# A change to a kernel

A Trainium2 kernel in raw Bass. Each change is traced through the code before it is run; then its result is given, and at the end why.

## The inputs

From the reference program:

~~~python
kernel_name = 'mk_gnn_resnorm_d1_gnn_r64_b60282'
_drawn_inputs = setup_inputs
def setup_inputs(seed: int=0):
    np.random.seed(seed)
    _w = jnp.asarray
    def _rec_inputs():
        import jax
        import jax.numpy as jnp
        _gk = jax.random.key(seed)
        x = -0.0002117 + 1 * jax.random.normal(jax.random.fold_in(_gk, 1), (100000, 256), jnp.float32)
        src = jax.random.randint(jax.random.fold_in(_gk, 2), (25000,), 0, 100000, jnp.int32)
        dst = jax.random.randint(jax.random.fold_in(_gk, 3), (25000,), 0, 100000, jnp.int32)
        _o = jnp.argsort(dst, stable=True)
        src = src[_o]
        dst = dst[_o]
        edge_weight = jax.random.uniform(jax.random.fold_in(_gk, 12), (25000,), jnp.float32, 0.0, 0.03125)
        return (x, src, dst, edge_weight)
    x, src, dst, edge_weight = _rec_inputs()
    def _L0_gnn_setup():
        import jax, jax.numpy as jnp
        import numpy as np
        N_NODES = 100000
        N_EDGES = 50000
        D_IN = 256
        N_BLOCKS = 4
        D_OUT = 256
        def _spmm(edge_src, edge_dst, edge_weight, feats, n_nodes):
            msgs = edge_weight[:, None] * feats[edge_src]
            return jax.ops.segment_sum(msgs, edge_dst, num_segments=n_nodes)
        key = jax.random.key(seed)
        ks = jax.random.split(key, 6)
        x = jax.random.normal(ks[0], (N_NODES, D_IN), dtype=jnp.float32)
        edge_src = jax.random.randint(ks[1], (N_EDGES,), 0, N_NODES, dtype=jnp.int32)
        edge_dst = jax.random.randint(ks[2], (N_EDGES,), 0, N_NODES, dtype=jnp.int32)
        edge_weight = jax.random.uniform(ks[3], (N_EDGES,), dtype=jnp.float32) / 32.0
        stdv_w = 1.0 / np.sqrt(D_OUT)
        shared_weight = jax.random.uniform(ks[4], (D_IN * N_BLOCKS, D_OUT), minval=-stdv_w, maxval=stdv_w, dtype=jnp.float32)
        stdv_b = 1.0 / np.sqrt(D_OUT)
        output_bias = jax.random.uniform(ks[5], (D_OUT,), minval=-stdv_b, maxval=stdv_b, dtype=jnp.float32)
        return {'x': x, 'edge_src': edge_src, 'edge_dst': edge_dst, 'edge_weight': edge_weight, 'shared_weight': shared_weight, 'output_bias': output_bias}
    _L0_gnn_all = _L0_gnn_setup()
    _L0_gnn_in = {k: v for k, v in _L0_gnn_all.items() if k in ('shared_weight', 'output_bias')}
    del _L0_gnn_all
    return {'x': x, 'src': src, 'dst': dst, 'edge_weight': edge_weight, 'L0_gnn_shared_weight': _L0_gnn_in['shared_weight'], 'L0_gnn_output_bias': _L0_gnn_in['output_bias']}
def setup_inputs(seed=0):
    import zlib
    import numpy as np
    out = dict(_drawn_inputs(seed))
    spreads = {}
    factors = {'edge_weight': 25.137}
    for name, (base, spread) in spreads.items():
        noise = np.random.default_rng([zlib.crc32(name.encode()), seed]).standard_normal(out[name].shape)
        drawn = base * np.exp(spread * noise) if base else spread * noise
        out[name] = jnp.asarray(drawn.astype(out[name].dtype))
    for name, factor in factors.items():
        out[name] = (out[name] * factor).astype(out[name].dtype)
    return out
~~~

## The kernel

This version passes the check below. Parts that the changes do not touch are left out, as marked.

~~~python
def gnn_program(nc, x, src, dst, edge_weight, weight, bias, out):
    import concourse.bass as bass
    from concourse import mybir
    from contextlib import ExitStack
    f32, i32 = mybir.dt.float32, mybir.dt.int32
    ALU = mybir.AluOpType
    ACT = mybir.ActivationFunctionType
    N, D = x.shape
    E = src.shape[0]
    P = 128
    KC = D // P
    BLOCKS = weight.shape[0] // D
    EPS = 1e-5
    RPP = 4
    UROWS = P * RPP
    UNITS = N // UROWS
    TAIL_ROWS = N - UNITS * UROWS
    TAIL_RPP = 2
    TAIL_P = TAIL_ROWS // TAIL_RPP
    assert TAIL_P * TAIL_RPP == TAIL_ROWS and TAIL_P % 16 == 0
    RING = 3
    BODIES = UNITS // RING
    assert BODIES * RING == UNITS
    EPT = P - 1
    G = 4
    TILES = -(-E // EPT)
    TILES += -TILES % (2 * G)
    GROUPS = TILES // G
    FULL = E // EPT
    REST = E - FULL * EPT
    SLOTS = 2 * P
    assert 0 < REST < EPT and P < FULL < SLOTS - 1 and TILES <= SLOTS
    A_START = 3
    A_END = A_START + GROUPS
    B_START = A_END + 2
    B_GROUPS = BODIES - B_START
    TABLE_OPS = 8
    STEPS = TILES // TABLE_OPS
    LISTED = A_START + STEPS
    assert STEPS * TABLE_OPS == TILES and LISTED + STEPS == A_END
    HALF = TABLE_OPS // 2
    MATCHED = TABLE_OPS // G
    MATCHES = G + 1
    KEYED = FULL + 1
    ABSENT = 1 << 23
    CROWS = TILES * P
    CB = 2 * G
    C_BODIES_MAX = TILES // CB
    C_BODIES_MIN = B_GROUPS * G // CB + 1
    assert B_GROUPS * G % CB == 0
    FIELDS = 4
    v_dram = nc.dram_tensor("v_rows", (CROWS, D), f32).ap()
    list_dram = nc.dram_tensor("packed_edges", (TILES * P, FIELDS), f32).ap()
    c2_list_dram = nc.dram_tensor("c2_list_rows", (CROWS, D), f32).ap()
    keys_out2_dram = nc.dram_tensor("keys_out2", (SLOTS * P,), f32).ap()
    c_dram = [nc.dram_tensor(f"c{n}_rows", (CROWS, D), f32).ap() for n in (1, 2)]
    tail_keys_dram = nc.dram_tensor("tail_keys", (SLOTS, P), f32).ap()
    keys_out_dram = nc.dram_tensor("keys_out", (SLOTS * P,), f32).ap()
    ctx = ExitStack()
    with ctx:
        def sb(name, shape, dt=f32):
            return ctx.enter_context(nc.sbuf_tensor(name, shape, dt))
        def pb(name):
            return ctx.enter_context(nc.psum_tensor(name, [P, 2 * D], f32))
        def sem(name):
            return ctx.enter_context(nc.semaphore(name))
        def sems(name, n):
            return [sem(f"{name}{k}") for k in range(n)]
# ... lines 69 to 86 left out
        ROWS = 2 * G
# ... lines 88 to 104 left out
        tail_node = sb("tail_node", [P, SLOTS], i32)
# ... lines 106 to 131 left out
        tailx_idx = [sb(f"tailx_idx{k}", [P, G], i32) for k in range(2)]
        tailo_idx = [sb(f"tailo_idx{k}", [P, G], i32) for k in range(2)]
# ... lines 134 to 155 left out
        tail_x = [x_ring[0][:, k * D:(k + 1) * D] for k in range(G)]
# ... lines 157 to 159 left out
        co = [o_ring[0][:, k * D:(k + 1) * D] for k in range(G)]
# ... lines 161 to 241 left out
        tailo_staged = sem("tailo_staged")
        tailx_in = sems("tailx_in", G)
# ... lines 244 to 255 left out
        scattered = sems("scattered", G)
        ctx.enter_context(nc.allow_non_contiguous_dma(reason="a few hundred single keys and four-byte table entries"))
        block = ctx.enter_context(nc.Block())
        def until(eng, s, value):
            if not isinstance(value, int) or value > 0:
                eng.wait_ge(s, value)
        def body_count(eng):
            eng.wait_ge(bodies_ready, 1)
            return eng.value_load(more_bodies[0:1, 0:1], min_val=0, max_val=C_BODIES_MAX - C_BODIES_MIN) + C_BODIES_MIN
        def phase_c_tiles(n_bodies):
            return TILES + CB * n_bodies
        PAIRS = 2 * UNITS + 1
        def unit_rows(ap, u):
            return ap[bass.ds(u * UROWS, UROWS), :].rearrange("(p r) d -> p (r d)", r=RPP)
        tail_rows = [ap[UNITS * UROWS:N, :].rearrange("(p r) d -> p (r d)", r=TAIL_RPP) for ap in (x, out)]
        @block.sync
        def _(sp):
            def as_column(ap):
                return ap.rearrange("(t o) -> t o", o=1)
# ... lines 275 to 281 left out
            for table, ap in ((dst_i, dst), (src_i, src), (w_l, edge_weight)):
# ... lines 283 to 285 left out
                sp.dma_start(table[FULL - P:FULL - P + 1, 1, 1:1 + REST],
                             ap[FULL * EPT:E].rearrange("(o c) -> o c", o=1)).then_inc(edges_loaded, 16)
            whole = dst[0:FULL * EPT].rearrange("(t c) -> t c", c=EPT)
            sp.dma_start(dst_i[1:P, 0, 0:1], whole[0:P - 1, EPT - 1:EPT]).then_inc(edges_loaded, 16)
            sp.dma_start(dst_i[0:FULL - P + 1, 1, 0:1], whole[P - 1:FULL, EPT - 1:EPT]).then_inc(edges_loaded, 16)
            sp.dma_start(next_i[:, 0, 0:EPT], whole[0:P, :]).then_inc(edges_loaded, 16)
            sp.dma_start(next_i[0:FULL - P, 1, 0:EPT], whole[P:FULL, :]).then_inc(edges_loaded, 16)
            sp.dma_start(next_i[FULL - P:FULL - P + 1, 1, 0:REST],
                         dst[FULL * EPT:E].rearrange("(o c) -> o c", o=1)).then_inc(edges_loaded, 16)
            sp.dma_start(next_i[:, 0, EPT:P], whole[1:P + 1, 0:1]).then_inc(edges_loaded, 16)
            sp.dma_start(next_i[0:FULL - P - 1, 1, EPT:P], whole[P + 1:FULL, 0:1]).then_inc(edges_loaded, 16)
            sp.dma_start(next_i[FULL - P - 1:FULL - P, 1, EPT:P],
                         as_column(dst[FULL * EPT:FULL * EPT + 1])).then_inc(edges_loaded, 16)
            sp.dma_start(list_dram.rearrange("(p c) f -> p (c f)", p=P), list_blank).then_inc(table_blank, 16)
            def load_unit(u, k):
                sp.wait_ge(xT_psum, 2 * u + 2)
                sp.dma_start(x_ring[k][:, :], unit_rows(x, u + RING)).then_inc(x_loaded[k], 16)
            def store_unit(u, k):
                sp.wait_ge(normed, u + 1)
                sp.dma_start(unit_rows(out, u), o_ring[k][:, :]).then_inc(stored[k], 16)
            def store_half(g, half, table=c_dram[0], before=0):
                sp.wait_ge(sum_copied, G * g + G * before + 2 * half + 2)
                sp.dma_start(table[bass.ds(g * (G * P) + 2 * half * P, 2 * P), :].rearrange("(k p) d -> p k d", p=P),
                             sums[0][:, 2 * half:2 * half + 2, :]).then_inc(halves_stored[half], 16)
            def blank_v(g):
                sp.dma_start(v_dram[bass.ds(g * (G * P), G * P), :].rearrange("(p r) d -> p (r d)", r=G),
                             bias4[:, :]).then_inc(v_blank, 16)
                sp.dma_start(c_dram[1][bass.ds(g * (G * P), G * P), :].rearrange("(p r) d -> p (r d)", r=G),
                             zeros).then_inc(c2_blank, 16)
            def load_keys(g):
                until(sp, keys_loaded, 16 * g)
                sp.dma_start(keys_out[:, bass.ds(g * (G * P), G * P)],
                             keys_out_dram[bass.ds(g * (G * P), G * P)].partition_broadcast(P)).then_inc(keys_loaded, 16)
            def dense_unit(i, k):
                u = RING * i + k
                load_unit(u, k)
                if not isinstance(u, int) or u >= RING:
                    store_unit(u - RING, k)
# ... lines 324 to 336 left out
            def body_a(i, last):
                g = i - A_START
                for k in range(RING):
                    dense_unit(i, k)
                    if k == 0 and not last:
                        load_keys(g + 1)
                    if k == 1:
                        blank_v(g)
                        store_half(g, 0)
                store_half(g, 1)
# ... lines 347 to 350 left out
            def load_keys2(g):
                until(sp, keys2_loaded, 16 * g)
                sp.dma_start(keys_out[:, bass.ds(g * (G * P), G * P)],
                             keys_out2_dram[bass.ds(g * (G * P), G * P)].partition_broadcast(P)).then_inc(keys2_loaded, 16)
# ... lines 355 to 357 left out
            sp.wait_ge(packed_blank, 1)
            rows = list_dram[0:TILES * EPT, :].rearrange("(t c) f -> t c f", c=EPT)
            sp.dma_start(packed[:, 0, 1:P, :], rows[0:P, :, :]).then_inc(packed_loaded, 16)
            sp.dma_start(packed[0:TILES - P, 1, 1:P, :], rows[P:TILES, :, :]).then_inc(packed_loaded, 16)
            sp.dma_start(packed[1:P, 0, 0, 0:1], rows[0:P - 1, EPT - 1, 0:1]).then_inc(packed_loaded, 16)
            sp.dma_start(packed[0:TILES - P, 1, 0, 0:1], rows[P - 1:TILES - 1, EPT - 1, 0:1]).then_inc(packed_loaded, 16)
            sp.dma_start(packed_next[:, 0:1], rows[1:P + 1, 0, 0:1]).then_inc(packed_loaded, 16)
            sp.dma_start(packed_next[0:TILES - P - 1, 1:2], rows[P + 1:TILES, 0, 0:1]).then_inc(packed_loaded, 16)
# ... lines 366 to 375 left out
            def body_b(i, last):
                g = i - B_START
                for k in range(RING):
                    u = RING * i + k
                    if not last:
                        load_unit(u, k)
                    elif k == 0:
# ... lines 383 to 387 left out
                    if k == 1:
                        store_half(g, 0, c2_list_dram, GROUPS)
                store_half(g, 1, c2_list_dram, GROUPS)
            with sp.Fori(B_START, BODIES - 1) as i:
                body_b(i, False)
            body_b(BODIES - 1, True)
            for u in range(UNITS - RING, UNITS):
                store_unit(u, u % RING)
            sp.wait_ge(normed, UNITS + 1)
            sp.dma_start(tail_rows[1], o_ring[0][0:TAIL_P, 0:TAIL_RPP * D]).then_inc(stored[0], 16)
            n_bodies = body_count(sp)
            with sp.Fori(B_GROUPS, 2 * n_bodies - 1) as g:
                load_keys2(g + 1)
                for half in range(2):
                    store_half(g, half, c2_list_dram, GROUPS)
            for half in range(2):
                store_half(2 * n_bodies - 1, half, c2_list_dram, GROUPS)
            for half in range(2):
                sp.wait_ge(halves_stored[half], n_bodies * 32 + 16 * GROUPS)
            def body_c(j):
                for k in range(CB):
                    n = CB * j + k
                    until(sp, t_psum, n - G + 1)
                    sp.dma_start(own_c2[k % G], c2_list_dram[bass.ds(n * P, P), :]).then_inc(own_loaded[k % G], 16)
            body_c(0)
            with sp.Fori(1, n_bodies) as j:
                body_c(j)
            for k in range(G):
                sp.wait_ge(v_scattered[k], n_bodies * (16 * CB // G))
            def body_d(j):
                for k in range(CB):
                    n = CB * j + k
                    until(sp, ta_psum, n - G + 1)
                    sp.dma_start(c1_in[k % G], c_dram[0][bass.ds(n * P, P), :]).then_inc(c1_loaded[k % G], 16)
                    until(sp, cy_copied, n - G + 1)
                    sp.dma_start(v_in[k % G], v_dram[bass.ds(n * P, P), :]).then_inc(v_loaded[k % G], 16)
            body_d(0)
            with sp.Fori(1, TILES // CB) as j:
                body_d(j)
            for k in range(RING):
                sp.wait_ge(stored[k], 16 * (BODIES + (k == 0)))
            for k in range(G):
                sp.wait_ge(scattered[k], 16 * GROUPS)
        @block.gpsimd
        def _(pool):
            pool.memset(ident[:, :], 0.0).then_inc(consts, 1)
            pool.wait_ge(consts, 1)
            pool.affine_select(out=ident[:, :], in_=ident[:, :], compare_op=ALU.not_equal, fill=1.0,
                               base=0, pattern=[[-1, P]], channel_multiplier=1).then_inc(identity_ready, 1)
            pool.iota(place_number, [[1, P]], base=0, channel_multiplier=0,
                      allow_small_or_imprecise_dtypes=True).then_inc(numbers_ready, 1)
            pool.iota(row_r[:, :, :], [[P * P, 2], [1, P]], base=0, channel_multiplier=P,
                      allow_small_or_imprecise_dtypes=True).then_inc(numbers_ready, 1)
            pool.iota(body_starts[:, :], [[CB * EPT, C_BODIES_MAX]], base=0, channel_multiplier=0,
                      allow_small_or_imprecise_dtypes=True).then_inc(numbers_ready, 1)
            pool.memset(ones[:, :], 1.0).then_inc(consts, 1)
            pool.memset(below[:, :], 1.0).then_inc(consts, 1)
            pool.memset(below_tile[:, :, :], 1.0).then_inc(consts, 1)
            pool.wait_ge(consts, 4)
            pool.affine_select(out=below[:, :], in_=below[:, :], compare_op=ALU.is_gt, fill=0.0,
                               base=0, pattern=[[1, P]], channel_multiplier=-1).then_inc(numbers_ready, 1)
            pool.affine_select(out=below_tile[:, :, :], in_=below_tile[:, :, :], compare_op=ALU.is_gt, fill=0.0,
                               base=0, pattern=[[-P, 2], [1, SLOTS]], channel_multiplier=-1).then_inc(numbers_ready, 1)
            nought = pool.alloc_register("nought")
            bound = pool.alloc_register("bound")
            pool.reg_mov(nought, 0)
            def limit(rows):
                pool.reg_add(bound, nought, rows - 1)
            def gather(dest, table, rows, index, s):
                pool.indirect_dma_start(dest, None, table, bass.IndirectOffsetOnAxis(ap=index, axis=0),
                                        bounds_check=bound, oob_is_err=False).then_inc(s, 16)
            def scatter(table, source, index, s):
                pool.indirect_dma_start(table, bass.IndirectOffsetOnAxis(ap=index, axis=0), source, None,
                                        bounds_check=bound, oob_is_err=False).then_inc(s, 16)
            def gather_a(g, k):
                pool.wait_ge(gather_staged, G * g + k + 1)
                limit(N)
                if not isinstance(g, int) or g > 0:
                    pool.wait_ge(summed, G * g - G + k + 1)
                    limit(N)
                gather(rows_in[k][:, :], x[:, :], N, gather_idx[0][:, k:k + 1], gathered[k])
            def gather_b(g, k):
                pool.wait_ge(gather_staged, G * g + (TILES + k + 1))
                limit(CROWS)
                pool.wait_ge(summed, G * g + (TILES - G + k + 1))
                limit(CROWS)
                gather(rows_in[k][:, :], c_dram[0][:, :], CROWS, gather_idx[0][:, k:k + 1], gathered[k])
            def scatter_c2(g, k):
                pool.wait_ge(c2_idx_staged, G * g + k + 1)
                limit(CROWS)
                pool.wait_ge(sum_copied, G * g + (TILES + k + 1))
                limit(CROWS)
                scatter(c_dram[1][:, :], sums[0][:, k, :], tailo_idx[0][:, k:k + 1], c2_scattered[k])
            def group_b(g, last=False):
                for k in range(G):
                    if not last:
                        gather_b(g + 1, k)
                    if k:
                        scatter_c2(g, k - 1)
                scatter_c2(g, G - 1)
# ... lines 488 to 501 left out
            def body_a(i, step):
                for k in range(G):
                    table_ops(i, step, range(MATCHED * k, MATCHED * k + MATCHED))
                    if step != "pack, last":
                        gather_a(i - A_START + 1, k)
# ... lines 507 to 512 left out
            with pool.Fori(A_START + 1, LISTED) as i:
                body_a(i, "look up")
            with pool.Fori(LISTED, A_END - 1) as i:
                body_a(i, "pack")
            body_a(A_END - 1, "pack, last")
            for half in range(2):
                pool.wait_ge(halves_stored[half], 16 * GROUPS)
                limit(CROWS)
            pool.wait_ge(c2_blank, 16 * GROUPS)
            limit(CROWS)
            for k in range(G):
                gather_b(0, k)
            group_b(0)
            with pool.Fori(1, B_GROUPS) as g:
                group_b(g)
            n_bodies = body_count(pool)
            with pool.Fori(B_GROUPS, 2 * n_bodies - 1) as g:
                group_b(g)
            group_b(2 * n_bodies - 1, True)
            for half in range(2):
                pool.wait_ge(halves_stored[half], n_bodies * 32 + 16 * GROUPS)
            for k in range(G):
                pool.wait_ge(c2_scattered[k], n_bodies * 32)
            pool.wait_ge(v_blank, 16 * GROUPS)
            pool.wait_ge(normed, UNITS + 1)
            for k in range(RING):
                pool.wait_ge(stored[k], 16 * (BODIES + (k == 0)))
            C_TILES = phase_c_tiles(n_bodies)
            LAG = 6
            def scatter_v(n, group, late):
                pool.wait_ge(v_copied, n + 1)
                limit(CROWS)
                pool.wait_ge(v_staged, group + 1)
                limit(CROWS)
                scatter(v_dram[:, :], v_out[late % G], tailo_idx[late // G][:, late % G:late % G + 1],
                        v_scattered[late % G])
            def body_c(j):
                for k in range(CB):
                    n = CB * j + k
                    if k % G == 0:
                        pool.wait_ge(gather_staged, C_TILES + (G + k // G + 1) + 2 * j)
                        limit(CROWS)
                    pool.wait_ge(summed, C_TILES + (k - ROWS + 1) + CB * j)
                    limit(CROWS)
                    gather(rows_in[k][:, :], c_dram[1][:, :], CROWS, gather_idx[k // G][:, k % G:k % G + 1],
                           gathered[k])
                    if not isinstance(j, int) or k >= LAG:
                        scatter_v(n - LAG, 2 * j + (k - LAG) // G, (k - LAG) % CB)
            body_c(0)
            with pool.Fori(1, n_bodies) as j:
                body_c(j)
            for k in range(CB - LAG, CB):
                scatter_v(CB * n_bodies - CB + k, 2 * n_bodies - 2 + k // G, k)
            def scatter_out(n, group, late):
                pool.wait_ge(cnormed, n + 1)
                limit(N)
                pool.wait_ge(tailo_staged, group + 1)
                limit(N)
                scatter(out[:, :], co[late % G], tailo_idx[late // G][:, late % G:late % G + 1], scattered[late % G])
            def body_d(j):
                for k in range(CB):
                    n = CB * j + k
                    if k % G == 0:
                        pool.wait_ge(tailx_staged, 2 * j + k // G + 1)
                        limit(N)
                    until(pool, ta_psum, n - G + 1)
                    limit(N)
                    gather(tail_x[k % G], x[:, :], N, tailx_idx[k // G][:, k % G:k % G + 1], tailx_in[k % G])
                    if not isinstance(j, int) or k >= LAG:
                        scatter_out(n - LAG, 2 * j + (k - LAG) // G, (k - LAG) % CB)
            body_d(0)
            with pool.Fori(1, TILES // CB) as j:
                body_d(j)
            for n in range(TILES - LAG, TILES):
                scatter_out(n, n // G, n % CB)
        @block.scalar
        def _(act):
            def copy_xT(p, k, rows=P):
                act.wait_ge(xT_psum, p + 1)
                until(act, y_psum, p - 1)
                view = [t[:, :].rearrange("p (q c) -> p q c", c=P)[:, :, 0:rows] for t in (xT[k % 2], ps_xT[k % 2])]
                act.copy(view[0], view[1]).then_inc(xT_copied, 1)
            def roots(u, slot, rows=P, tiles=RPP):
                act.wait_ge(var_ready, u + 1)
                act.activation(std[slot][0:rows, 0:tiles], mean_var[slot][0:rows, 0:tiles, 1], ACT.Sqrt,
                               bias=eps[0:rows, :]).then_inc(std_ready, 1)
            def normalise(u, slot, turn, half, rows=P):
                if half == 0:
                    act.wait_ge(shift_ready, u + 1)
                    until(act, stored[slot], 16 * turn)
                for r in (2 * half, 2 * half + 1):
                    last = act.activation(o_ring[slot][0:rows, r * D:(r + 1) * D], y_ring[slot][0:rows, r * D:(r + 1) * D],
                                          ACT.Identity, bias=shift[slot][0:rows, r:r + 1],
                                          scale=rstd[slot][0:rows, r:r + 1])
                if half == 1 or rows < P:
                    last.then_inc(normed, 1)
            def await_sum(e, carried):
                if carried:
                    act.wait_ge(carry_ready, e + 2)
                else:
                    act.wait_ge(summed, e + 1)
            def copy_sum(e, k, uses, carried, scatters=None):
                await_sum(e, carried)
                if k % 2 == 0:
                    until(act, halves_stored[k // 2], 16 * uses)
                if scatters is not None:
                    until(act, c2_scattered[k], 16 * scatters)
                act.copy(sums[0][:, k, :], ps_sum[k % 2][:, 0:D]).then_inc(sum_copied, 1)
            def pair(i, k):
                copy_xT(2 * RING * i + k, k % 2)
                unit_steps(i, k)
            def unit_steps(i, k):
                u, slot, half = RING * i + k // 2, k // 2, k % 2
                if half == 0 and (not isinstance(u, int) or u >= 3):
                    normalise(u - 3, slot, i - 1, 1)
                if half == 1 and (not isinstance(u, int) or u >= 1):
                    roots(u - 1, (slot - 1) % RING)
                if half == 1 and (not isinstance(u, int) or u >= 2):
                    normalise(u - 2, (slot - 2) % RING, i - (slot < 2), 0)
            def count_tiles(step, ks):
                for k in ks:
                    last = act.activation(sign_out[k], first_keys, ACT.Sign, scale=-1.0,
                                          bias=source_key[:, bass.ds(TABLE_OPS * step + k, 1)],
                                          accum_out=signs[:, bass.ds(TABLE_OPS * step + k, 1)])
                if ks[-1] == TABLE_OPS - 1:
                    last.then_inc(signs_ready, 1)
# ... lines 639 to 664 left out
            body_a(B_START, False, True)
            with act.Fori(B_START + 1, BODIES) as i:
                body_a(i, False, True)
            copy_xT(2 * UNITS, 0, TAIL_P)
# ... lines 669 to 676 left out
            n_bodies = body_count(act)
            with act.Fori(B_GROUPS, 2 * n_bodies) as g:
                for k in range(G):
                    copy_sum(TILES + G * g + k, k, g + GROUPS, k < G - 1, g)
            for half in range(2):
                act.wait_ge(halves_stored[half], n_bodies * 32 + 16 * GROUPS)
            for k in range(G):
                act.wait_ge(c2_scattered[k], n_bodies * 32)
            C_TILES = phase_c_tiles(n_bodies)
            def body_c(j):
                for k in range(CB):
                    n = CB * j + k
                    await_sum(C_TILES + n, k < CB - 1)
                    until(act, t_psum, n - G + 1)
                    act.copy(sums[0][:, k % G, :], ps_sum[k % 2][:, 0:D]).then_inc(sum_copied, 1)
                    act.wait_ge(t_psum, n + 1)
                    until(act, v_psum, n - 1)
                    act.copy(xT[k % 2][:, :], ps_xT[k % 2][:, :]).then_inc(t_copied, 1)
            body_c(0)
            with act.Fori(1, n_bodies) as j:
                body_c(j)
            act.wait_ge(normed, UNITS + 1)
            act.wait_ge(v_psum, n_bodies * CB)
            def c_roots(n, k):
                act.wait_ge(cvar_ready, n + 1)
                act.activation(cstd[k % G][:, :], cmv[k % G][:, 1:2], ACT.Sqrt, bias=eps[:, :]).then_inc(cstd_ready, 1)
            def c_normalise(n, k, turn):
                act.wait_ge(cshift_ready, n + 1)
                until(act, scattered[k % G], 16 * turn)
                act.activation(co[k % G], cy[k % G], ACT.Identity, bias=cshift[k % G][:, :],
                               scale=crstd[k % G][:, :]).then_inc(cnormed, 1)
            def d_tile(n, j, k):
                act.wait_ge(ta_psum, n + 1)
                until(act, cy_psum, n - 1)
                act.copy(xT[k % 2][:, :], ps_xT[k % 2][:, :]).then_inc(ta_copied, 1)
                if not isinstance(n, int) or n >= 2:
                    c_roots(n - 2, (k - 2) % G)
                if not isinstance(n, int) or n >= 3:
                    c_normalise(n - 3, (k - 3) % G, j - (k < 3))
            for n in range(2 * G):
                d_tile(n, n // G, n % G)
            with act.Fori(2, GROUPS) as j:
                for k in range(G):
                    d_tile(G * j + k, j, k)
            c_roots(TILES - 2, (TILES - 2) % G)
            c_normalise(TILES - 3, (TILES - 3) % G, GROUPS - 1)
            c_roots(TILES - 1, (TILES - 1) % G)
            c_normalise(TILES - 2, (TILES - 2) % G, GROUPS - 1)
            c_normalise(TILES - 1, (TILES - 1) % G, GROUPS - 1)
        @block.tensor
        def _(pe):
            pe.wait_ge(identity_ready, 1)
            pe.wait_ge(w0_ready, KC)
            def turn_pair(p, k, i, rows=P):
                slot, half = k // 2, k % 2
                if half == 0:
                    pe.wait_ge(x_loaded[slot], 16 * i + 16)
                until(pe, xT_copied, p - 1)
                for r in range(2):
                    for c in range(KC):
                        at = (2 * half + r) * D + c * P
                        q = r * KC + c
                        last = pe.transpose(ps_xT[half][:, q * P:q * P + rows], x_ring[slot][0:rows, at:at + P],
                                            ident[0:rows, 0:rows])
                return last.then_inc(xT_psum, 1)
            def multiply_part(p, half, q, rows=P):
                if q == 0:
                    pe.wait_ge(xT_copied, p + 1)
                    until(pe, y_copied, p - 1)
                r, c = q // KC, q % KC
                last = pe.matmul(ps_y[half][0:rows, r * D:(r + 1) * D], xT[half][:, q * P:q * P + rows],
                                 w_sb[:, c, :], start=c == 0, stop=c == KC - 1)
                if q == 2 * KC - 1:
                    last.then_inc(y_psum, 1)
            def multiply_pair(p, half, rows=P):
                for q in range(2 * KC):
                    multiply_part(p, half, q, rows)
            def sum_tile(e, k, row):
                pe.wait_ge(sel_ready, e + 1)
                pe.wait_ge(carry_ready, e + 1)
                until(pe, sum_copied, e - 1)
                pe.matmul(ps_sum[k % 2][:, 0:D], sel[k % G][:, :], rows_in[row][:, :],
                          start=True, stop=True).then_inc(summed, 1)
            def body_a(i, tiles, b=False):
                for k in range(2 * RING):
                    p = 2 * RING * i + k
                    turn_pair(p, k, i)
                    if not isinstance(p, int) or p >= 1:
                        multiply_pair(p - 1, (k - 1) % 2)
                    if tiles and k >= 2:
                        e = TILES + G * (i - B_START) if b else G * (i - A_START)
                        sum_tile(e + (k - 2), k - 2, k - 2)
            def turn_lists(lists, done):
                for q, rows in enumerate(lists):
                    for h in range(2):
                        at = (2 * (q % 2) + h) * P
                        last = pe.transpose(ps_list[q // 2][:, at:at + P], rows[h], ident[:, :])
                last.then_inc(done, 1)
# ... lines 775 to 797 left out
            last.then_inc(based, 1)
            with pe.Fori(LISTED, A_END) as i:
                body_a(i, True)
            body_a(A_END, False)
# ... lines 802 to 804 left out
            body_a(A_END + 1, False)
            with pe.Fori(B_START, BODIES) as i:
                body_a(i, True, True)
            turn_pair(2 * UNITS, 0, BODIES, TAIL_P)
            multiply_pair(2 * UNITS - 1, 1)
            multiply_pair(2 * UNITS, 0, rows=TAIL_P)
            n_bodies = body_count(pe)
            with pe.Fori(B_GROUPS, 2 * n_bodies) as g:
                for k in range(G):
                    sum_tile(TILES + G * g + k, k, k)
            C_TILES = phase_c_tiles(n_bodies)
            pe.wait_ge(xT_copied, PAIRS)
            pe.wait_ge(y_copied, PAIRS)
            def turn_rows(banks, rows, done):
                for r, part in enumerate(rows):
                    for c in range(KC):
                        q = r * KC + c
                        last = pe.transpose(banks[:, q * P:(q + 1) * P], part[:, c * P:(c + 1) * P], ident[:, :])
                last.then_inc(done, 1)
            def multiply(k, first, done):
                for q in range(2 * KC):
                    last = pe.matmul(ps_y[k % 2][:, 0:D], xT[k % 2][:, q * P:(q + 1) * P], w_sb[:, first + q, :],
                                     start=q == 0, stop=q == 2 * KC - 1)
                last.then_inc(done, 1)
            def multiply_v(n, k):
                pe.wait_ge(t_copied, n + 1)
                until(pe, v_copied, n - 1)
                multiply(k, 2 * KC, v_psum)
            def body_c(j):
                for k in range(CB):
                    n = CB * j + k
                    sum_tile(C_TILES + n, k, k)
                    if not isinstance(n, int) or n > 0:
                        multiply_v(n - 1, k - 1)
                    pe.wait_ge(own_loaded[k % G], 32 * j + 16 * (k // G) + 16)
                    pe.wait_ge(sum_copied, C_TILES + n + 1)
                    until(pe, t_copied, n - 1)
                    turn_rows(ps_xT[k % 2], (own_c2[k % G], sums[0][:, k % G, :]), t_psum)
            body_c(0)
            with pe.Fori(1, n_bodies) as j:
                body_c(j)
            multiply_v(CB * n_bodies - 1, CB - 1)
            pe.wait_ge(t_copied, CB * n_bodies)
            pe.wait_ge(v_copied, CB * n_bodies)
            def multiply_d(n, k):
                pe.wait_ge(ta_copied, n + 1)
                until(pe, cy_copied, n - 1)
                multiply(k, 0, cy_psum)
            def body_d(j):
                for k in range(G):
                    n = G * j + k
                    pe.wait_ge(tailx_in[k], 16 * j + 16)
                    pe.wait_ge(c1_loaded[k], 16 * j + 16)
                    until(pe, ta_copied, n - 1)
                    turn_rows(ps_xT[k % 2], (tail_x[k], c1_in[k]), ta_psum)
                    if not isinstance(n, int) or n > 0:
                        multiply_d(n - 1, k - 1)
            body_d(0)
            with pe.Fori(1, GROUPS) as j:
                body_d(j)
            multiply_d(TILES - 1, TILES - 1)
        @block.vector
        def _(dve):
            dve.memset(dst_i[:, :, :], -1).then_inc(blank, 1)
            dve.memset(next_i[:, :, :], -1).then_inc(blank, 1)
            dve.memset(src_i[:, :, :], ABSENT).then_inc(blank, 1)
            blank_fields = list_blank.rearrange("p (c f) -> p c f", f=FIELDS)
            for f, value in enumerate((-1.0, 0.0, float(ABSENT), float(ABSENT))):
                last = dve.memset(blank_fields[:, :, f], value)
            last.then_inc(blank, 1)
            dve.memset(w_l[:, :, 1:P], 0.0)
            dve.memset(w_l[:, :, 0:1], 1.0).then_inc(blank, 1)
            dve.memset(src_tail[:, :], ABSENT)
            for k in range(G):
                dve.memset(rows_in[k][:, :], 0.0)
            dve.memset(eps[:, :], EPS).then_inc(blank, 1)
            dve.wait_ge(weights_loaded, 16 * (1 + RPP))
            dve.wait_ge(identity_ready, 1)
            for c in range(KC):
                dve.tensor_tensor(w_sb[:, c, c * P:(c + 1) * P], w_sb[:, c, c * P:(c + 1) * P], ident[:, :],
                                  ALU.add).then_inc(w0_ready, 1)
            def columns(dest, table, t, n):
                return dve.tensor_scalar(dest, table[:, bass.ds(t, n)], 0, None, ALU.add)
            def copy_y(p, u, slot, half, rows=P):
                dve.wait_ge(y_psum, p + 1)
                until(dve, normed, u - RING + 1)
                dve.tensor_tensor(y_ring[slot][0:rows, half * 2 * D:(half + 1) * 2 * D], ps_y[half][0:rows, :],
                                  bias2[0:rows, :], ALU.add).then_inc(y_copied, 1)
            def unit_stats(p, slot, half, rows=P):
                dve.wait_ge(y_copied, p + 1)
                for r in (2 * half, 2 * half + 1):
                    last = dve.bn_stats(stats[slot][0:rows, r, :], y_ring[slot][0:rows, r * D:(r + 1) * D])
                last.then_inc(stats_ready, 1)
            def unit_inverse(u, slot, rows=P, tiles=RPP):
                dve.wait_ge(std_ready, u + 1)
                dve.reciprocal(rstd[slot][0:rows, 0:tiles], std[slot][0:rows, 0:tiles]).then_inc(rstd_ready, 1)
            def unit_variance(slot, rows=P, tiles=RPP):
                for r in range(tiles):
                    last = dve.bn_aggr(mean_var[slot][0:rows, r, :], stats[slot][0:rows, r, :])
                last.then_inc(var_ready, 1)
            def unit_shift(u, slot, rows=P, tiles=RPP):
                dve.wait_ge(rstd_ready, u + 1)
                dve.scalar_tensor_tensor(out=shift[slot][0:rows, 0:tiles], in0=mean_var[slot][0:rows, 0:tiles, 0],
                                         scalar=-1.0, in1=rstd[slot][0:rows, 0:tiles], op0=ALU.mult,
                                         op1=ALU.mult).then_inc(shift_ready, 1)
            def unit_end(u, k):
                dve.wait_ge(stats_ready, 2 * u + 2)
                if not isinstance(u, int) or u >= 1:
                    unit_inverse(u - 1, (k - 1) % RING)
                unit_variance(k)
                if not isinstance(u, int) or u >= 1:
                    unit_shift(u - 1, (k - 1) % RING)
            def select(e, k, t, weights, keys=key_in):
                until(dve, summed, e - G + 1)
                dve.tensor_scalar(sel[k % G][:, :], keys_out[:, bass.ds(t * P, P)], keys[:, bass.ds(t, 1)],
                                  weights[:, bass.ds(t, 1)], ALU.is_equal, ALU.mult).then_inc(sel_ready, 1)
            def carry_of(e, gathers, k, before):
                dve.wait_ge(gathered[k], 16 * gathers + 16)
                if before is None:
                    dve.memset(rows_in[k][0:1, :], 0.0).then_inc(carry_ready, 1)
                elif before == "psum":
                    dve.wait_ge(summed, e)
                    dve.tensor_copy(rows_in[k][0:1, :], ps_sum[(k - 1) % 2][0:1, 0:D]).then_inc(carry_ready, 1)
                else:
                    dve.wait_ge(sum_copied, e)
                    dve.tensor_copy(rows_in[k][0:1, :], sums[0][0:1, G - 1, :]).then_inc(carry_ready, 1)
            def stage_table(i, step, half):
# ... lines 932 to 939 left out
                else:
                    t = TABLE_OPS * (i - STEPS) + HALF * half
                    for f, table in enumerate((key_in, w1, src_tail, own)):
                        columns(record[:, to, f], table, t, HALF)
                    columns(table_idx[:, to], place, t, HALF).then_inc(table_staged, 1)
            def match_tails(step, part):
                for k in range(MATCHED * part, MATCHED * part + MATCHED):
                    last = dve.scalar_tensor_tensor(out=match_out[k], in0=tails_found[:, k, :],
                                                    scalar=source_key[:, bass.ds(TABLE_OPS * step + k, 1)],
                                                    in1=place_number, op0=ALU.is_equal, op1=ALU.mult,
                                                    accum_out=place_found[:, k:k + 1])
                last.then_inc(matched, 1)
# ... lines 952 to 961 left out
            def copy_pair(i, k):
                copy_y(2 * RING * i + k, RING * i + k // 2, k // 2, k % 2)
            def measure_pair(i, k):
                u, slot, half = RING * i + k // 2, k // 2, k % 2
                unit_stats(2 * RING * i + k, slot, half)
                if half:
                    unit_end(u, slot)
            def dense_body(i, pairs=range(2 * RING)):
                for k in pairs:
                    copy_pair(i, k)
                    measure_pair(i, k)
            def next_index(g, k, last, b=False):
                if not last:
                    columns(gather_idx[0][:, k:k + 1], src_tail2 if b else src_node, G * g + G + k,
                            1).then_inc(gather_staged, 1)
                if b:
                    until(dve, c2_scattered[k], 16 * g)
                    columns(tailo_idx[0][:, k:k + 1], own2, G * g + k, 1).then_inc(c2_idx_staged, 1)
            def body_a(i, step, last=False, before_last_pair=None, b=False):
                g = i - B_START if b else i - A_START
# ... lines 982 to 985 left out
                found = step == "look up" and not (isinstance(g, int) and g == 0)
                dve.wait_ge(keys2_loaded if b else keys_loaded, 16 * g + 16)
                select(e, 0, t, weights, keys)
                copy_pair(i, 0)
# ... lines 990 to 1036 left out
            def after(instruction, s, count):
                count[0] += 1
                instruction.then_inc(s, 1)
                dve.wait_ge(s, count[0])
# ... lines 1041 to 1050 left out
            dve.memset(later[:, :], float(ABSENT)).then_inc(tables_ready, 1)
            columns(gather_idx[0][:, :], src_node, 0, G).then_inc(gather_staged, G)
            dense_body(0, range(2 * RING - 1, 2 * RING))
            dense_body(1, range(2 * RING - 1))
# ... lines 1055 to 1127 left out
            dve.wait_ge(packed_tables, 1)
            columns(gather_idx[0][:, :], src_tail2, 0, G).then_inc(gather_staged, G)
            dense_body(A_END + 1, range(2, 2 * RING))
            body_a(B_START, None, b=True)
# ... lines 1132 to 1154 left out
            C_TILES = phase_c_tiles(n_bodies)
# ... lines 1156 to 1160 left out
            def stage_c(g, half):
                columns(gather_idx[half][:, :], src_tail2, G * g, G).then_inc(gather_staged, 1)
            def copy_v(n, k, turn):
                dve.wait_ge(v_psum, n + 1)
                until(dve, v_scattered[k % G], 16 * turn)
                dve.tensor_tensor(v_out[k % G], ps_y[k % 2][:, 0:D], bias4[:, 0:D], ALU.add).then_inc(v_copied, 1)
            def body_c(j):
                select(C_TILES + CB * j, 0, CB * j, w_packed, key_in2)
                carry_of(C_TILES + CB * j, 2 * n_bodies + GROUPS + j, 0, None if isinstance(j, int) and j == 0 else "sums")
                select(C_TILES + CB * j + 1, 1, CB * j + 1, w_packed, key_in2)
                for k in range(CB):
                    n, g = CB * j + k, 2 * j + k // G
                    if k % G == 0:
                        stage_c(g + 1, (k // G + 1) % 2)
                    if k + 1 < CB:
                        carry_of(C_TILES + n + 1, 2 * n_bodies + GROUPS + j if k + 1 < G else j, k + 1, "psum")
                    if k + 2 < CB:
                        select(C_TILES + n + 2, k + 2, n + 2, w_packed, key_in2)
                    if k % G == 1:
                        for q in range(G):
                            until(dve, v_scattered[q], 16 * (g - 1))
                        columns(tailo_idx[k // G][:, :], own2, G * g, G).then_inc(v_staged, 1)
                    if not isinstance(n, int) or n > 0:
                        copy_v(n - 1, k - 1, g - (k % G == 0))
            stage_c(0, 0)
            body_c(0)
            body_c(1)
            with dve.Fori(2, n_bodies) as j:
                body_c(j)
            copy_v(CB * n_bodies - 1, CB - 1, 2 * n_bodies - 1)
            for q in range(G):
                dve.wait_ge(v_scattered[q], n_bodies * (16 * CB // G))
            def stage_d(g, half):
                columns(tailx_idx[half][:, :], tail_node, G * g, G).then_inc(tailx_staged, 1)
            def c_copy(n, k, use):
                dve.wait_ge(cy_psum, n + 1)
                dve.wait_ge(v_loaded[k % G], 16 * use)
                until(dve, cnormed, n - G + 1)
                dve.tensor_tensor(cy[k % G], ps_y[k % 2][:, 0:D], v_in[k % G], ALU.add).then_inc(cy_copied, 1)
                dve.wait_ge(cy_copied, n + 1)
                dve.bn_stats(cstats[k % G][:, :], cy[k % G]).then_inc(cstats_ready, 1)
            def c_inverse(n, k):
                dve.wait_ge(cstd_ready, n + 1)
                dve.reciprocal(crstd[k % G][:, :], cstd[k % G][:, :]).then_inc(crstd_ready, 1)
            def c_variance(k):
                dve.bn_aggr(cmv[k % G][:, :], cstats[k % G][:, :]).then_inc(cvar_ready, 1)
            def c_shift(n, k):
                dve.wait_ge(crstd_ready, n + 1)
                dve.scalar_tensor_tensor(out=cshift[k % G][:, :], in0=cmv[k % G][:, 0:1], scalar=-1.0,
                                         in1=crstd[k % G][:, :], op0=ALU.mult, op1=ALU.mult).then_inc(cshift_ready, 1)
            def c_finish(n, k, use):
                if not isinstance(n, int) or n >= 1:
                    c_copy(n - 1, k - 1, use)
                    dve.wait_ge(cstats_ready, n)
                    if not isinstance(n, int) or n >= 2:
                        c_inverse(n - 2, k - 2)
                    c_variance(k - 1)
                    if not isinstance(n, int) or n >= 2:
                        c_shift(n - 2, k - 2)
            def body_d(j):
                for k in range(CB):
                    n, g = CB * j + k, 2 * j + k // G
                    if k % G == 0:
                        for q in range(G):
                            until(dve, tailx_in[q], 16 * g)
                        stage_d(g + 1, (k // G + 1) % 2)
                    if k % G == 1:
                        for q in range(G):
                            until(dve, scattered[q], 16 * (g - 1))
                        columns(tailo_idx[k // G][:, :], tail_node, G * g, G).then_inc(tailo_staged, 1)
                    c_finish(n, k, g + (k % G > 0))
            stage_d(0, 0)
            body_d(0)
            with dve.Fori(1, TILES // CB) as j:
                body_d(j)
            c_finish(TILES, TILES, GROUPS)
            c_inverse(TILES - 1, TILES - 1)
            c_shift(TILES - 1, TILES - 1)
_INS = ["x", "src", "dst", "edge_weight", "L0_gnn_shared_weight", "L0_gnn_output_bias"]
def kernel(**inputs):
    import numpy as _np
    import concourse.bacc as _bacc
    from concourse import mybir as _mybir
    from concourse.bass_utils import run_bass_kernel_spmd as _run
    nc = _bacc.Bacc("TRN2", target_bir_lowering=False, num_devices=1)
    arrays, args = {}, []
    for name in _INS:
        a = _np.ascontiguousarray(inputs[name])
        arrays[f"in_{name}"] = a
        args.append(nc.dram_tensor(f"in_{name}", a.shape, _mybir.dt.from_np(a.dtype), kind="ExternalInput").ap())
    out = nc.dram_tensor("out_rows", inputs["x"].shape, _mybir.dt.float32, kind="ExternalOutput").ap()
    gnn_program(nc, *args, out)
    r = _run(nc, [arrays], core_ids=[0])
    return r.results[0]["out_rows"]
~~~

## The check

Each version is built for the chip and then run in the instruction-level simulator with its race detector on. The run must end, and the outputs must be finite and agree with the reference within bounds. A version can fail by a data race, a semaphore race, a deadlock, NaN or inf, wrong values, a read of memory that it has not written, or a refusal by the build. The simulator fills memory that was never written with NaN and refuses most reads of bytes that still belong to an earlier tile. The race detector takes semaphore waits and drains, with what follows from them, as order. Queue order serves between TensorE's matmuls and transposes, except in the row-tile case below; on another engine it does not order a compute instruction's write after an earlier compute instruction's read, whatever the distance. It also counts as data races, when nothing orders them, two engines on one PSUM bank and 32-partition quadrant, reads included; two matmuls from different row tiles of one tiling mode into one bank and quadrant; and two Pool instructions in which different Q7 cores both read or both write the same 16 partitions, the cores being counted from each operand's start partition. A wait on an engine's compute instruction covers its earlier compute instructions. Most reads of SBUF or PSUM bytes last written under another tensor's name are refused, padding included.

## Change 1, to the kernel above

~~~diff
--- before.py
+++ after.py
@@ -26,6 +26,9 @@
     TILES = -(-E // EPT)
     TILES += -TILES % (2 * G)
     GROUPS = TILES // G
+    REAL = -(-E // EPT)
+    REAL_BODIES = REAL // (2 * G)
+    LAST_P = 16 * (-(-(E - (REAL - 1) * EPT + 1) // 16))
     FULL = E // EPT
     REST = E - FULL * EPT
     SLOTS = 2 * P
@@ -414,20 +417,21 @@
                 body_c(j)
             for k in range(G):
                 sp.wait_ge(v_scattered[k], n_bodies * (16 * CB // G))
-            def body_d(j):
-                for k in range(CB):
+            def body_d(j, tiles=CB):
+                for k in range(tiles):
                     n = CB * j + k
                     until(sp, ta_psum, n - G + 1)
                     sp.dma_start(c1_in[k % G], c_dram[0][bass.ds(n * P, P), :]).then_inc(c1_loaded[k % G], 16)
                     until(sp, cy_copied, n - G + 1)
                     sp.dma_start(v_in[k % G], v_dram[bass.ds(n * P, P), :]).then_inc(v_loaded[k % G], 16)
             body_d(0)
-            with sp.Fori(1, TILES // CB) as j:
+            with sp.Fori(1, REAL_BODIES) as j:
                 body_d(j)
+            body_d(REAL_BODIES, REAL - CB * REAL_BODIES)
             for k in range(RING):
                 sp.wait_ge(stored[k], 16 * (BODIES + (k == 0)))
             for k in range(G):
-                sp.wait_ge(scattered[k], 16 * GROUPS)
+                sp.wait_ge(scattered[k], 16 * (REAL // G + (k < REAL % G)))
         @block.gpsimd
         def _(pool):
             pool.memset(ident[:, :], 0.0).then_inc(consts, 1)
@@ -568,22 +572,27 @@
                 limit(N)
                 pool.wait_ge(tailo_staged, group + 1)
                 limit(N)
-                scatter(out[:, :], co[late % G], tailo_idx[late // G][:, late % G:late % G + 1], scattered[late % G])
-            def body_d(j):
-                for k in range(CB):
+                rows = LAST_P if isinstance(n, int) and n == REAL - 1 else P
+                scatter(out[:, :], co[late % G][0:rows, :], tailo_idx[late // G][0:rows, late % G:late % G + 1],
+                        scattered[late % G])
+            def body_d(j, tiles=CB):
+                for k in range(tiles):
                     n = CB * j + k
                     if k % G == 0:
                         pool.wait_ge(tailx_staged, 2 * j + k // G + 1)
                         limit(N)
                     until(pool, ta_psum, n - G + 1)
                     limit(N)
-                    gather(tail_x[k % G], x[:, :], N, tailx_idx[k // G][:, k % G:k % G + 1], tailx_in[k % G])
-                    if not isinstance(j, int) or k >= LAG:
+                    rows = LAST_P if isinstance(n, int) and n == REAL - 1 else P
+                    gather(tail_x[k % G][0:rows, :], x[:, :], N, tailx_idx[k // G][0:rows, k % G:k % G + 1],
+                           tailx_in[k % G])
+                    if not isinstance(n, int) or n >= LAG:
                         scatter_out(n - LAG, 2 * j + (k - LAG) // G, (k - LAG) % CB)
             body_d(0)
-            with pool.Fori(1, TILES // CB) as j:
+            with pool.Fori(1, REAL_BODIES) as j:
                 body_d(j)
-            for n in range(TILES - LAG, TILES):
+            body_d(REAL_BODIES, REAL - CB * REAL_BODIES)
+            for n in range(REAL - LAG, REAL):
                 scatter_out(n, n // G, n % CB)
         @block.scalar
         def _(act):
@@ -715,14 +724,16 @@
                     c_normalise(n - 3, (k - 3) % G, j - (k < 3))
             for n in range(2 * G):
                 d_tile(n, n // G, n % G)
-            with act.Fori(2, GROUPS) as j:
+            with act.Fori(2, REAL // G) as j:
                 for k in range(G):
                     d_tile(G * j + k, j, k)
-            c_roots(TILES - 2, (TILES - 2) % G)
-            c_normalise(TILES - 3, (TILES - 3) % G, GROUPS - 1)
-            c_roots(TILES - 1, (TILES - 1) % G)
-            c_normalise(TILES - 2, (TILES - 2) % G, GROUPS - 1)
-            c_normalise(TILES - 1, (TILES - 1) % G, GROUPS - 1)
+            for n in range(REAL - REAL % G, REAL):
+                d_tile(n, n // G, n % G)
+            c_roots(REAL - 2, (REAL - 2) % G)
+            c_normalise(REAL - 3, (REAL - 3) % G, (REAL - 3) // G)
+            c_roots(REAL - 1, (REAL - 1) % G)
+            c_normalise(REAL - 2, (REAL - 2) % G, (REAL - 2) // G)
+            c_normalise(REAL - 1, (REAL - 1) % G, (REAL - 1) // G)
         @block.tensor
         def _(pe):
             pe.wait_ge(identity_ready, 1)
@@ -850,8 +861,8 @@
                 pe.wait_ge(ta_copied, n + 1)
                 until(pe, cy_copied, n - 1)
                 multiply(k, 0, cy_psum)
-            def body_d(j):
-                for k in range(G):
+            def body_d(j, tiles=G):
+                for k in range(tiles):
                     n = G * j + k
                     pe.wait_ge(tailx_in[k], 16 * j + 16)
                     pe.wait_ge(c1_loaded[k], 16 * j + 16)
@@ -860,9 +871,10 @@
                     if not isinstance(n, int) or n > 0:
                         multiply_d(n - 1, k - 1)
             body_d(0)
-            with pe.Fori(1, GROUPS) as j:
+            with pe.Fori(1, REAL // G) as j:
                 body_d(j)
-            multiply_d(TILES - 1, TILES - 1)
+            body_d(REAL // G, REAL % G)
+            multiply_d(REAL - 1, REAL - 1)
         @block.vector
         def _(dve):
             dve.memset(dst_i[:, :, :], -1).then_inc(blank, 1)
@@ -1217,8 +1229,8 @@
                     c_variance(k - 1)
                     if not isinstance(n, int) or n >= 2:
                         c_shift(n - 2, k - 2)
-            def body_d(j):
-                for k in range(CB):
+            def body_d(j, tiles=CB):
+                for k in range(tiles):
                     n, g = CB * j + k, 2 * j + k // G
                     if k % G == 0:
                         for q in range(G):
@@ -1231,11 +1243,16 @@
                     c_finish(n, k, g + (k % G > 0))
             stage_d(0, 0)
             body_d(0)
-            with dve.Fori(1, TILES // CB) as j:
+            with dve.Fori(1, REAL_BODIES) as j:
                 body_d(j)
-            c_finish(TILES, TILES, GROUPS)
-            c_inverse(TILES - 1, TILES - 1)
-            c_shift(TILES - 1, TILES - 1)
+            body_d(REAL_BODIES, REAL - CB * REAL_BODIES)
+            if REAL % G == 1:
+                for q in range(G):
+                    dve.wait_ge(scattered[q], 16 * (REAL // G - 1))
+                columns(tailo_idx[REAL // G % 2][:, :], tail_node, G * (REAL // G), G).then_inc(tailo_staged, 1)
+            c_finish(REAL, REAL, (REAL - 1) // G + 1)
+            c_inverse(REAL - 1, REAL - 1)
+            c_shift(REAL - 1, REAL - 1)
 _INS = ["x", "src", "dst", "edge_weight", "L0_gnn_shared_weight", "L0_gnn_output_bias"]
 def kernel(**inputs):
     import numpy as _np
~~~

### Trace

1. The hunks in order.
 - Constants: `REAL`, `REAL_BODIES`, `LAST_P`.
 - sync: `body_d(j, tiles)`, a peeled body, and new final counts on `scattered[k]`.
 - gpsimd: gather and scatter of the last tile cut to `LAST_P` rows, the lag test moved from `k` to `n`, a peeled body, and a tail over `range(REAL - LAG, REAL)`.
 - scalar: loop to `REAL // G`, one peeled `d_tile`, and a new drain.
 - tensor: loop to `REAL // G`, a peeled body, and `multiply_d(REAL - 1, REAL - 1)`.
 - vector: a peeled body, a separate `tailo_idx` staging, and a drain at `REAL`.

2. Constants. E = 25000 and EPT = 127 give FULL = 196, REST = 108, REAL = 197, TILES = 200, GROUPS = 50. REAL_BODIES = 24, REAL // G = 49, REAL % G = 1. LAST_P comes from 25000 - 196*127 + 1 = 109, rounded up to 112. The peeled CB bodies have 5 tiles, n = 192..196.

3. Do tiles 197..199 or slots 112..127 of tile 196 carry an output row? `dst_i[0:FULL - P + 1, 1, 0:1]` fills slot 0 for tiles 128..196 only. `table[FULL - P:FULL - P + 1, 1, 1:1 + REST]` fills slots 1..108 of tile 196. Everything later keeps key -1 and next key -1 from the memsets. `next_i[68, 1, 0:108]` leaves next = -1 at slot 108, so the last run ends there. Real slots are 0..108, inside 112 rows. The lines that make `tail_node` are left out; from these tables there is no run end in the dropped part.

4. sync, n = 192..196. Slot 0 gets its 50th load of `c1_in` and `v_in` (tile 196); slots 1..3 have 49. Before reloading slot 0 it waits `ta_psum` >= 193 and `cy_copied` >= 193, so tile 192 has been consumed from both. Final waits are `scattered[0]` >= 800 and the others >= 784. Tiles 0..196 scatter 50 times on slot 0 and 49 times on each other slot, so these are exact totals.

5. gpsimd gathers. n = 192 waits `tailx_staged` >= 49 and n = 196 waits >= 50. Vector's `stage_d(0)` plus `stage_d(g + 1)` give the 50th with group 49, at j = 24, k = 0. The target half is (0 + 1) % 2 = 1, and the gather at k = 4 reads `tailx_idx[1][0:112, 0:1]`. They match.

6. Does the lag test still select the same scatters? For j = 0, n equals k, so 6 and 7 scatter tiles 0 and 1. In the `Fori` n is no int, so all scatter. At j = 24, n = 192..196 scatter 186..190; k = 0 gives group 48 + (-6)//4 = 46 and late = 2, and 186 = 4*46 + 2. The tail loop does 191..196. Every tile is scattered once. Tile 196 uses group 49 and late = 4, hence `co[0]` and `tailo_idx[1]` column 0.

7. Partial rows. `tail_x[0][0:112, :]` is written by the last gather, while PE's `turn_rows` reads all 128 partitions of it. Are partitions 112..127 written? They hold what an earlier gather into slot 0 or the dense phase's `x_ring[0]` left there, under the same tensor name. The contents are finite and each row is computed independently: transposing, multiplying by the weights and normalising mix no rows. The scatter takes rows 0..111 of `co[0]`, so the stale rows never leave. PE reads after `tailx_in[0]` >= 800; the tile 192 gather completed before `ta_psum` 193, which gates the new gather, so two gathers never share the semaphore in flight. The Trainium skill's DMA page gives SWDGE's full increment of 16 on completion whatever the shape, so 112 rows do not alter the counts. Index and data have equal row counts.

8. tensor. The `Fori` covers groups 1..48 (to n = 195), then `body_d(49, 1)` does n = 196: waits `tailx_in[0]` and `c1_loaded[0]` at 800, both reachable. `until(ta_copied, 195)` frees `ps_xT[0]` from tile 194. `multiply_d(195, -1)` uses bank index 1, right for an odd tile. Finally `multiply_d(196, 196)` uses index 0 after `ta_copied` 197 and `cy_copied` 195. The latter frees `ps_y[0]` from tile 194.

9. scalar. Groups 2..48, then `d_tile(196, 49, 0)`: `c_roots(194, 2)` and `c_normalise(193, 1, 48)`. Slot 1 has had 48 scatters before 193 (tiles 1..189), correct. The drain is roots 195, normalise 194 with turn 48, roots 196, normalise 195 with turn 48, normalise 196 with turn 49. Normalise 196 waits `scattered[0]` >= 784, reached by tile 192's scatter, which gpsimd issues before tile 196's and which needs only `cnormed` 193.

10. vector, peeled body. k = 0 waits `tailx_in` 768 and stages group 49; k = 1 waits `scattered` 752 and stages `tailo_idx[0]` for group 48. k = 4 waits `tailx_in[q]` >= 784. Slots 0..3 have their 49th gathers at n = 192..195, whose waits do not depend on this stage, so it is reachable. `stage_d(50, 0)` then reads columns 200..203 of 256 and overwrites `tailx_idx[0]` after its readers finished. Its extra increment has no waiter demanding an exact value.

11. vector, separate staging. Tiles = 5 drops k = 5, which held the staging of group 49. The `if REAL % G == 1` block supplies it: waits `scattered[q]` >= 768, then writes `tailo_idx[49 % 2 = 1]`. The last reader of that half is group 47, tiles 188..191, each the 48th scatter of its slot, so 768 covers it. `tailo_staged` becomes 50, as scatter 196 requires.

12. Could that wait close a cycle? Scatter 191 is in gpsimd's tail loop, after gather 196 and scatter 190. Gather 196 needs `tailx_staged` 50 and `ta_psum` 193, both already attainable. Scatter 191 needs `cnormed` 192, from `d_tile(194)`, which needs `cshift_ready` 192 from `c_finish(193)`. All of that precedes the block on vector. The queue advances.

13. vector drain. `c_finish(197, 197, 50)`: `c_copy(196)` waits `cy_psum` 197, `v_loaded[0]` 800 and `cnormed` 193. Normalise 192 occurs in `d_tile(195)`, so 193 is reached. `c_inverse(195)` needs roots 195, which follows `c_finish(196)`'s variance. `c_variance(196)` then releases roots 196, and `c_shift(195)` releases normalise 195. The closing inverse and shift of 196 feed the last normalise. No circular wait. `cmv[0]` is rewritten after `cstd_ready` 196, which covers roots 192; its shift read precedes `cshift_ready` 193, covered by `cnormed` 193.

14. Semaphore values with two scatters on one slot: scatter 192 requires `cnormed` 193, and normalise 192 waits `scattered[0]` >= 768 first. So the vector wait at 768 is met only by completed earlier scatters, with no mixing of increments.

15. Weighing: no fault was found. The riskiest access is the rewrite of `tailo_idx[1]` outside the loop, closed by `dve.wait_ge(scattered[q], 16 * (REAL // G - 1))`. Next is the 112-row last tile, closed by `LAST_P` exceeding 109 slots. The residual doubt is the unseen making of `tail_node`. The forecast is a pass.

Verdict before the run: it passes the check (chance of passing: 90 in 100).

### Result

The version passed the check. It also gave the right result on a Trainium2 chip.

## Why change 1 passed

A near version deadlocked:

~~~text
DeadlockException: Deadlock detected!
simulate(): machine quiescent with 6 timeline(s) still parked — deadlock:
  Core 0: PL waits for ACT, ACT waits for PL.
  The program has branches, so an instruction said to be still to come may never run.
  Core 0: PL is stuck at I-1729 (EventSemaphore, just before kernel.py:464): cnormed (Sem216) is 190 and must be >= 192. ACT I-2783 (Activation, kernel.py:715) adds 1 on each pass of its loop, and ACT is stuck in that loop at I-2793; 7 more instructions would add to it.
[cut]
~~~

From that version to this one:

~~~diff
--- before.py
+++ after.py
@@ -587,5 +587,5 @@
                     gather(tail_x[k % G][0:rows, :], x[:, :], N, tailx_idx[k // G][0:rows, k % G:k % G + 1],
                            tailx_in[k % G])
-                    if not isinstance(j, int) or k >= LAG:
+                    if not isinstance(n, int) or n >= LAG:
                         scatter_out(n - LAG, 2 * j + (k - LAG) // G, (k - LAG) % CB)
             body_d(0)
@@ -1247,4 +1247,8 @@
                 body_d(j)
             body_d(REAL_BODIES, REAL - CB * REAL_BODIES)
+            if REAL % G == 1:
+                for q in range(G):
+                    dve.wait_ge(scattered[q], 16 * (REAL // G - 1))
+                columns(tailo_idx[REAL // G % 2][:, :], tail_node, G * (REAL // G), G).then_inc(tailo_staged, 1)
             c_finish(REAL, REAL, (REAL - 1) // G + 1)
             c_inverse(REAL - 1, REAL - 1)
~~~

The peeled `body_d(REAL_BODIES, REAL - CB * REAL_BODIES)` on gpsimd has j = 24, a Python int, and k = 0..4. `if not isinstance(n, int) or n >= LAG:` is true there (n = 192..196), so it scatters tiles 186..190, and the tail loop scatters 191..196. Each tile is scattered once.

The near version tested `not isinstance(j, int) or k >= LAG`. With j = 24 and k at most 4 it skipped tiles 186..190, and the queue went straight to tile 191. That matches the message: PL waits for `cnormed` >= 192 and it is 190. The next normalise, tile 190, waits `scattered[2]` >= 16*47 = 752. Only tiles 2..182 of that slot were scattered, 46 times, which is 736. So ACT waits for PL, most likely at this wait; seven normalises (190..196) were left.

The second hunk closes a later fault, not run alone. Without the `if REAL % G == 1` block `tailo_staged` ends at 49, while tile 196's scatter waits for 50. The passing version's block gives the 50th after `scattered[q]` >= 768.

The deciding rule comes from the code: a slot's next normalise needs its previous scatter, and a trace-time guard decides whether that scatter exists.

The trace in hindsight. The forecast was right. Step 6 decided it: it recounted the scatters of the peeled body and found 186..190 present, exactly those the near version lacks. Step 11 covered the other differing hunk: five tiles drop k = 5, and the added block restores the staging of group 49.

Step 9 is false in one phrase: tile 192's scatter "needs only `cnormed` 193". `scatter_out` also waits `tailo_staged` >= 49, which the peeled vector body's k = 1 staging supplies, so the conclusion stands. The other numbers recount correctly.

Steps 3 and 15 rested on left-out lines that make `tail_node`. The pass and the right result on the chip settle for these inputs the doubt whether the 112-row cut loses an output row.

To carry over. When a lagged software pipeline gains a peeled, shortened body, recheck every guard that tells a Python int from a loop register, and count that each late operation and each index staging is still issued once.
